# Fourth block-scale row and the FFN residual output step moved onto the Vector engine, with their semaphores regrouped

A Trainium2 kernel in raw Bass, reviewed for correctness before it was run.

## The reference

~~~python
import numpy as np
import jax
import jax.numpy as jnp
def _softmax(x, axis=-1):
    return jax.nn.softmax(x, axis=axis)
def _gelu(x):
    return jax.nn.gelu(x, approximate=True)
def _silu(x):
    return jax.nn.silu(x)
def _sigmoid(x):
    return jax.nn.sigmoid(x)
def _layernorm(x, axis=-1, eps=1e-05):
    m = jnp.mean(x, axis=axis, keepdims=True)
    v = jnp.var(x, axis=axis, keepdims=True)
    return (x - m) / jnp.sqrt(v + eps)
def _scatter_add(tgt, idx, src, axis=0):
    return tgt.at[idx].add(src)
def _segment_sum(src, seg, n):
    return jax.ops.segment_sum(src, seg, n)
kernel_name = 'mk_xattn_ffn_d1_seqx_r4_a66b46'
def setup_inputs(seed: int=0):
    np.random.seed(seed)
    _w = jnp.asarray
    def _rec_inputs():
        import jax
        import jax.numpy as jnp
        _rk = jax.random.key(seed)
        x = 7.22e-05 + 1 * jax.random.normal(jax.random.fold_in(_rk, 1), (2, 1024, 256), jnp.float32)
        _lenS = 1024 - jax.random.randint(jax.random.fold_in(_rk, 7), (2,), 0, max(1, 1024 // 4) + 1, jnp.int32)
        _lenS2 = 154 - jax.random.randint(jax.random.fold_in(_rk, 8), (2,), 0, max(1, 154 // 4) + 1, jnp.int32)
        _ctx_1024P = jax.random.normal(jax.random.fold_in(_rk, 11), (2, 16, 256), jnp.float32)
        _ctx_1024c = jax.random.dirichlet(jax.random.fold_in(_rk, 511), 0.3 * jnp.ones((16,), jnp.float32), (2, 154))
        _ctx_1024t = jnp.einsum('bsk,bkd->bsd', _ctx_1024c, _ctx_1024P)
        _ctx_1024t = _ctx_1024t * jax.lax.rsqrt(jnp.mean(jnp.square(_ctx_1024t)) + 1e-12) * 0.953939
        ctx_1024 = 4.13588e-05 + 0.999923 * (_ctx_1024t + 0.3 * jax.random.normal(jax.random.fold_in(_rk, 611), (2, 154, 256), jnp.float32))
        return (x, ctx_1024)
    x, ctx_1024 = _rec_inputs()
    def _L0_xattn_setup():
        import jax, jax.numpy as jnp
        import numpy as np
        B, N, D = (4, 512, 256)
        H, DK, DV = (16, 64, 64)
        key = jax.random.key(seed)
        ks = jax.random.split(key, 8)
        s = 0.03
        return {'query': jax.random.normal(ks[0], (B, N, D), jnp.float32), 'key': jax.random.normal(ks[1], (B, N, D), jnp.float32), 'value': jax.random.normal(ks[2], (B, N, D), jnp.float32), 'proj_q': jax.random.normal(ks[3], (H, D, DK), jnp.float32) * s, 'bias_q': jnp.zeros((1, H, 1, DK), jnp.float32), 'proj_k': jax.random.normal(ks[4], (H, D, DK), jnp.float32) * s, 'bias_k': jnp.zeros((1, H, 1, DK), jnp.float32), 'proj_v': jax.random.normal(ks[5], (H, D, DV), jnp.float32) * s, 'bias_v': jnp.zeros((1, H, 1, DV), jnp.float32), 'w_out': jax.random.normal(ks[6], (D, H * DV), jnp.float32) * s}
    _L0_xattn_all = _L0_xattn_setup()
    _L0_xattn_in = {k: v for k, v in _L0_xattn_all.items() if k in ('proj_q', 'bias_q', 'proj_k', 'bias_k', 'proj_v', 'bias_v', 'w_out')}
    del _L0_xattn_all
    def _L0_ffn_setup():
        import jax, jax.numpy as jnp
        import numpy as np
        BLOCK = 16
        _GRID = jnp.array([0.0, 0.5, 1.0, 1.5, 2.0, 3.0, 4.0, 6.0], dtype=jnp.float32)
        _MID = jnp.array([0.25, 0.75, 1.25, 1.75, 2.5, 3.5, 5.0], dtype=jnp.float32)
        def fp4_quant_dequant(x):
            shape = x.shape
            xb = x.reshape(shape[:-1] + (shape[-1] // BLOCK, BLOCK))
            scale = jnp.max(jnp.abs(xb), axis=-1, keepdims=True) / 6.0
            scale = jnp.maximum(scale, jnp.float32(1e-12))
            xn = xb / scale
            idx = jnp.searchsorted(_MID, jnp.abs(xn))
            q = _GRID[idx] * jnp.sign(xn) * scale
            return q.reshape(shape)
        def fp4_linear(x, w):
            xq = fp4_quant_dequant(x)
            wq = fp4_quant_dequant(w)
            return jnp.einsum('bsk,nk->bsn', xq, wq)
        key = jax.random.key(seed)
        k1, k2, k3, k4 = jax.random.split(key, 4)
        H, I = (256, 704)
        x = jax.random.normal(k1, (4, 1024, H), dtype=jnp.float32)
        w_gate = jax.random.normal(k2, (I, H), dtype=jnp.float32) * 0.02
        w_up = jax.random.normal(k3, (I, H), dtype=jnp.float32) * 0.02
        w_down = jax.random.normal(k4, (H, I), dtype=jnp.float32) * 0.02
        return {'x': x, 'w_gate': w_gate, 'w_up': w_up, 'w_down': w_down}
    _L0_ffn_all = _L0_ffn_setup()
    _L0_ffn_in = {k: v for k, v in _L0_ffn_all.items() if k in ('w_gate', 'w_up', 'w_down')}
    del _L0_ffn_all
    return {'x': x, 'ctx_1024': ctx_1024, 'L0_xattn_proj_q': _L0_xattn_in['proj_q'], 'L0_xattn_bias_q': _L0_xattn_in['bias_q'], 'L0_xattn_proj_k': _L0_xattn_in['proj_k'], 'L0_xattn_bias_k': _L0_xattn_in['bias_k'], 'L0_xattn_proj_v': _L0_xattn_in['proj_v'], 'L0_xattn_bias_v': _L0_xattn_in['bias_v'], 'L0_xattn_w_out': _L0_xattn_in['w_out'], 'L0_ffn_w_gate': _L0_ffn_in['w_gate'], 'L0_ffn_w_up': _L0_ffn_in['w_up'], 'L0_ffn_w_down': _L0_ffn_in['w_down']}
def reference(x, ctx_1024, L0_xattn_proj_q, L0_xattn_bias_q, L0_xattn_proj_k, L0_xattn_bias_k, L0_xattn_proj_v, L0_xattn_bias_v, L0_xattn_w_out, L0_ffn_w_gate, L0_ffn_w_up, L0_ffn_w_down):
    import jax
    import jax.numpy as jnp
    def _L0_xattn_ref(query, key, value, proj_q, bias_q, proj_k, bias_k, proj_v, bias_v, w_out):
        import jax, jax.numpy as jnp
        import numpy as np
        B, N, D = (4, 512, 256)
        H, DK, DV = (16, 64, 64)
        scale = jnp.sqrt(jnp.asarray(proj_q.shape[-1], query.dtype))
        q = jnp.einsum('bnd,hdk->bhnk', query, proj_q) + bias_q
        k = jnp.einsum('bnd,hdk->bhnk', key, proj_k) + bias_k
        v = jnp.einsum('bnd,hdv->bhnv', value, proj_v) + bias_v
        logits = jnp.einsum('bhqk,bhnk->bhqn', q, k) / scale
        attn = jax.nn.softmax(logits, axis=-1)
        heads = jnp.einsum('bhqn,bhnv->bhqv', attn, v)
        hid = jnp.transpose(heads, (0, 2, 1, 3)).reshape(heads.shape[0], heads.shape[2], -1)
        return hid @ w_out.T
    def _L0_ffn_ref(x, w_gate, w_up, w_down):
        import jax, jax.numpy as jnp
        import numpy as np
        BLOCK = 16
        _GRID = jnp.array([0.0, 0.5, 1.0, 1.5, 2.0, 3.0, 4.0, 6.0], dtype=jnp.float32)
        _MID = jnp.array([0.25, 0.75, 1.25, 1.75, 2.5, 3.5, 5.0], dtype=jnp.float32)
        def fp4_quant_dequant(x):
            shape = x.shape
            xb = x.reshape(shape[:-1] + (shape[-1] // BLOCK, BLOCK))
            scale = jnp.max(jnp.abs(xb), axis=-1, keepdims=True) / 6.0
            scale = jnp.maximum(scale, jnp.float32(1e-12))
            xn = xb / scale
            idx = jnp.searchsorted(_MID, jnp.abs(xn))
            q = _GRID[idx] * jnp.sign(xn) * scale
            return q.reshape(shape)
        def fp4_linear(x, w):
            xq = fp4_quant_dequant(x)
            wq = fp4_quant_dequant(w)
            return jnp.einsum('bsk,nk->bsn', xq, wq)
        gate = fp4_linear(x, w_gate)
        y = fp4_linear(x, w_up)
        h = jax.nn.silu(gate) * y
        return fp4_linear(h, w_down)
    x = x + _L0_xattn_ref(_layernorm(x, axis=-1), ctx_1024, ctx_1024, L0_xattn_proj_q, L0_xattn_bias_q, L0_xattn_proj_k, L0_xattn_bias_k, L0_xattn_proj_v, L0_xattn_bias_v, L0_xattn_w_out)
    x = x + _L0_ffn_ref(_layernorm(x, axis=-1), L0_ffn_w_gate, L0_ffn_w_up, L0_ffn_w_down)
    return x
_drawn_inputs = setup_inputs
def setup_inputs(seed=0):
    import zlib
    import numpy as np
    out = dict(_drawn_inputs(seed))
    spreads = {'L0_xattn_bias_q': (0.0, 0.8),
     'L0_xattn_bias_k': (0.0, 0.8),
     'L0_xattn_bias_v': (0.0, 0.1)}
    factors = {'L0_xattn_proj_q': 2.876, 'L0_xattn_proj_k': 2.821}
    for name, (base, spread) in spreads.items():
        noise = np.random.default_rng([zlib.crc32(name.encode()), seed]).standard_normal(out[name].shape)
        drawn = base * np.exp(spread * noise) if base else spread * noise
        out[name] = jnp.asarray(drawn.astype(out[name].dtype))
    for name, factor in factors.items():
        out[name] = (out[name] * factor).astype(out[name].dtype)
    return out
~~~

## The kernel before

This version passed the check below.

Parts that the change does not touch are left out, as marked.

~~~python
from contextlib import ExitStack
import numpy as np
import concourse.bass as bass
from concourse import mybir
ALU = mybir.AluOpType
ACT = mybir.ActivationFunctionType
AX = mybir.AxisListType
F32 = mybir.dt.float32
F16 = mybir.dt.float16
I32 = mybir.dt.int32
P = 128
B, N, D = 2, 1024, 256
L = 154
H, DK = 16, 64
F = 704
BLOCK = 16
EPS = 1e-5
NEWTON = 3
LN_STEPS = 10 + 3 * NEWTON
KC = D // P
STEPS = N // P
PAIRS = H // 2
PW = 2 * L
QUADS = PAIRS // 2
QW = 2 * PW
SC = H * L
CHUNKS = -(-SC // P)
SCP = CHUNKS * P
GROUPS = CHUNKS // 4
W1 = 2 * F
W1T = W1 // P
GU = F // 2
FC = -(-F // P)
FP_ = FC * P
WALL = W1T * D + KC * F
W_STEPS = 6
WSLICE = WALL // W_STEPS
WS = 16.0
VWS = 1.0 / 16.0
VW_SCALE = WS * WS * VWS
LOGIT = 1.0 / (WS * WS * DK ** 0.5)
FS = 32.0
HS = 16.0
TURN_LAG = 3
DOWN_LAG = 4
MAGIC = 1.5 * 2.0 ** 22
SIXTH = float(np.float32(1) / np.float32(6))
BELOW = 1.0 - 2.0 ** -24
GRID = 2.0 ** 22
def shift(i, s, d):
    return i + (s + d) // 2, (s + d) % 2
def peeled(i, n):
    return isinstance(i, int) and i == n
def last_tile(i, s):
    return peeled(i, STEPS - 1) and s == 1
def exists(i):
    return not isinstance(i, int) or 0 <= i < STEPS
def wait(eng, sem, value):
    if not isinstance(value, int) or value > 0:
        eng.wait_ge(sem, value)
def step_of(t):
    return t // 2, t % 2
def steps(eng, body, first=1, last=STEPS - 1):
# ... lines 64 to 69 left out
def xattn_ffn_kernel(nc, x, ctx_in, proj_q, bias_q, proj_k, bias_k, proj_v, bias_v, w_out,
                     w_gate, w_up, w_down, out):
    with ExitStack() as ctx:
        def sb(name, shape, dt):
            return ctx.enter_context(nc.sbuf_tensor(name, shape, dt))
        def sem(name):
            return ctx.enter_context(nc.semaphore(name))
# ... lines 77 to 79 left out
        kT_h = sb("kT_h", [P, B, PAIRS, L], F16)
        kT_l = sb("kT_l", [P, B, PAIRS, L], F16)
        vw = sb("vw", [P, B, CHUNKS, 2 * D], F16)
        wot_h = sb("wot_h", [P, PAIRS, D], F16)
        wot_l = sb("wot_l", [P, PAIRS, D], F16)
        wffn = sb("wffn", [P, WALL], F32)
        ident = sb("ident", [P, P], F32)
        biasT = sb("biasT", [P, 3 * PAIRS], F32)
        stats = sb("stats", [P, B * STEPS, 6], F32)
        ln = sb("ln", [P, 11, B * STEPS], F32)
        MEAN, RSTD, MINUS_MEAN = 8, 9, 10
        xn = sb("xn", [P, B, D], F32)
        xnT_h = sb("xnT_h", [P, KC, B * P], F16)
        xnT_l = sb("xnT_l", [P, KC, B * P], F16)
        negmax = sb("negmax", [P, 2, H], F32)
        ebias = sb("ebias", [P, 2, H], F32)
        rsum = sb("rsum", [P, 2, H], F32)
        rinv = sb("rinv", [P, 2, H], F32)
        below = sb("below", [P, 1], F32)
        unused = sb("unused", [P, 2], F32)
        bias_rows = sb("bias_rows", [3 * PAIRS, P], F32)
        RAW = H * KC * DK
        arena = sb("arena", [P, 6 * RAW], F32)
        raw = {n: arena[:, j * RAW:(j + 1) * RAW] for j, n in enumerate("qkvo")}
        arena16 = arena[:, 4 * RAW:6 * RAW].bitcast(F16)
        wk_h, wk_l, wv_h, wv_l = (arena16[:, j * RAW:(j + 1) * RAW].rearrange("p (c n) -> p c n", c=KC)
                                  for j in range(4))
        q_h, q_l = (raw["q"].bitcast(F16)[:, j * RAW:(j + 1) * RAW]
# ... lines 108 to 113 left out
        wtmp = [arena[:, QT0 + j * WSLICE:QT0 + (j + 1) * WSLICE] for j in range(2)]
        wtmp.append(sb("wtmp2", [P, WSLICE], F32)[:, :])
        arena2 = sb("arena2", [P, 4 * B * SCP], F16)
        vbd_h, vbd_l = (arena2[:, j * 2 * B * SCP:(j + 1) * 2 * B * SCP]
# ... lines 118 to 147 left out
        ps = ctx.enter_context(nc.psum_tensor("ps", [P, 8, 512], F32))
        T_BANK, O_BANK, Q_BANK = 4, 6, 7
        HT_BANK, D_BANK, XT_BANK = 4, 6, 7
        RING = 6
# ... lines 152 to 160 left out
        q_mm, q_high, q_low = sem("q_mm"), sem("q_high"), sem("q_low")
        scored, max_done, ebias_ready = sem("scored"), sem("max_done"), sem("ebias_ready")
        exp_done, rinv_ready, normed = sem("exp_done"), sem("rinv_ready"), sem("normed")
        pt_mm, pt_high, pt_low = sem("pt_mm"), sem("pt_high"), sem("pt_low")
        mixed, x1_ready = sem("mixed"), sem("x1_ready")
        wscaled, wvalued, wpower = sem("wscaled"), sem("wvalued"), sem("wpower")
        wmagic, wgrid = sem("wmagic"), sem("wgrid")
        wq_round, wq_done = sem("wq_round"), sem("wq_done")
        wt_mm, wt_high, wt_low, pad2_zero = sem("wt_mm"), sem("wt_high"), sem("wt_low"), sem("pad2_zero")
        xcentred, xnormed, xscaled, xvalued, xlowered = sem("xcentred"), sem("xnormed"), sem("xscaled"), sem("xvalued"), sem("xlowered")
        xmagic, xsummed, xgrid, xq_done = sem("xmagic"), sem("xsummed"), sem("xgrid"), sem("xq_done")
        xqt_mm, xqt_high, xqt_low = sem("xqt_mm"), sem("xqt_high"), sem("xqt_low")
        gu_mm, silu_done, hid_ready = sem("gu_mm"), sem("silu_done"), sem("hid_ready")
        hscaled, hlowered, hvalued = sem("hscaled"), sem("hlowered"), sem("hvalued")
        hmagic, hsummed, hgrid, hq_done = sem("hmagic"), sem("hsummed"), sem("hgrid"), sem("hq_done")
        hq_last = sem("hq_last")
        LAST_STEPS = 6
        ht_mm, ht_high, ht_low = sem("ht_mm"), sem("ht_high"), sem("ht_low")
        down_mm, y_copied, y_ready = sem("down_mm"), sem("y_copied"), sem("y_ready")
        stored = [sem("stored0"), sem("stored1")]
        J_BIAS = 0
        J_CTX = 1
        J_K = J_CTX + KC
        J_WO = J_K + PAIRS
        J_V = J_WO + PAIRS // 2
        J_VW = J_V + PAIRS
        J_END = J_VW + B * CHUNKS // 2
        WT_JOBS = [("w1", c, j) for c in range(KC) for j in range(0, W1T, 4)] + \
# ... lines 189 to 194 left out
        def wt_bank(n):
            return n % 4 if n < W1_JOBS else HT_BANK + n % 2
        def ht_bank(i, s):
            from_end = 2 * STEPS - (2 * i + s) if isinstance(i, int) else 0
# ... lines 199 to 209 left out
        def pairs_of(c):
            return [p for p in range(PAIRS) if PW * p < P * (c + 1) and PW * (p + 1) > P * c]
        def spread(v):
            return v.unsqueeze(2).to_broadcast([P, v.shape[1], BLOCK])
        def blocks(v):
            return v.rearrange("p (b e) -> p b e", e=BLOCK)
        def both(v):
            return v.rearrange("p s n -> p (s n)")
        def by_chunk(name):
# ... lines 219 to 227 left out
        def _(sp):
# ... lines 229 to 236 left out
            for b in range(B):
                sp.dma_start(xs[:, b, 0], x[b, 0:P]).then_inc(ld_x0, 16)
            sp.dma_start(raw["o"].rearrange("p (r n) -> p r n", r=KC),
                         w_out.rearrange("(r p) n -> p r n", p=P)).then_inc(ld_o, 16)
            load_proj("v", proj_v, ld_v)
            for b in range(B):
                sp.dma_start(xs[:, b, 1:], x[b, P:N].rearrange("(i p) d -> p i d", p=P)).then_inc(ld_x, 16)
            load_proj("q", proj_q, ld_q)
            full, rest = F // P, F % P
# ... lines 246 to 250 left out
            def store(i):
                for s in range(B):
                    wait(sp, y_ready, 2 * i + s + 1)
                    sp.dma_start(out[s, bass.ds(i * P, P), :], y[:, s, :]).then_inc(stored[s], 16)
            with sp.Fori(0, STEPS) as i:
                store(i)
            for s in range(B):
                sp.wait_ge(stored[s], 16 * STEPS)
        @block.tensor
        def _(pe):
# ... lines 261 to 264 left out
            def free(n):
                before = [m for m in range(n) if bank_of(m) == bank_of(n)]
                if before:
                    wait(pe, job_low, before[-1] + 1)
            pe.wait_ge(ident_ready, 1)
            pe.wait_ge(ld_bias, 48)
# ... lines 271 to 308 left out
            def turn_x(i):
                pe.wait_ge(xn_ready, i + 1)
                wait(pe, q_low, QUADS * i)
                v = xn[:, :, :].rearrange("p s (d c) -> p s c d", c=KC)
                for c in range(KC):
# ... lines 314 to 316 left out
            def query(i, j):
# ... lines 318 to 321 left out
                else:
                    wait(pe, q_low, j - 1)
                for k in range(2):
                    p = 2 * j + k
# ... lines 326 to 329 left out
            def score(i, s, j):
                n = QUADS * (2 * i + s) + j
                if s == 0:
                    pe.wait_ge(q_low, QUADS * i + j + 1)
                wait(pe, exp_done, n - 1)
                for k in range(2):
                    p = 2 * j + k
# ... lines 337 to 342 left out
            def turn_p(i, s, g):
                pe.wait_ge(normed, QUADS * (2 * i + s) + last_quad(g) + 1)
                wait(pe, pt_low, GROUPS * (2 * i + s) + g - 1)
                for k in range(4):
                    last = pe.transpose(ps[:, T_BANK + (s + g) % 2, k * P:(k + 1) * P],
                                        prob[:, s, g * 512 + k * P:g * 512 + (k + 1) * P], ident[:, :])
                last.then_inc(pt_mm, 1)
            def mix(i, s, g):
                if g == 0:
                    wait(pe, x1_ready, 2 * i + s)
                pe.wait_ge(pt_low, GROUPS * (2 * i + s) + g + 1)
                for k in range(4):
# ... lines 355 to 417 left out
            def turn_xq(i, s):
                t = 2 * i + s
                pe.wait_ge(xq_done, i + 1)
                wait(pe, xqt_low, t)
                for c in range(KC):
                    last = pe.transpose(ps[:, XT_BANK, c * P:(c + 1) * P], xq[:, s, c * P:(c + 1) * P], ident[:, :])
                last.then_inc(xqt_mm, 1)
            def gate_up(i, s):
                t = 2 * i + s
                pe.wait_ge(xqt_low, t + 1)
                wait(pe, hid_ready, t)
                for m in range(4):
                    for c in range(KC):
# ... lines 431 to 434 left out
            def turn_h(i, s):
                t = 2 * i + s
                if last_tile(i, s):
                    pe.wait_ge(hq_last, LAST_STEPS)
                else:
                    pe.wait_ge(hq_done, t + 1)
                if ht_bank(i, s) == HT_BANK:
                    wait(pe, ht_low, t - 2 if last_tile(i, s) else t)
                else:
                    pe.wait_ge(hid_ready, 2 * STEPS)
                for c in range(FC):
                    last = pe.transpose(ps[:, ht_bank(i, s) + c // 4, (c % 4) * P:(c % 4 + 1) * P],
                                        hq[:, s, c * P:(c + 1) * P], ident[:, :])
                last.then_inc(ht_mm, 1)
            def down(i, s):
                t = 2 * i + s
                pe.wait_ge(ht_low, t + 1)
                wait(pe, y_copied, t)
                for c in range(FC):
                    last = three(ps[:, D_BANK, 0:D], hT_h[:, s, c * P:(c + 1) * P], hT_l[:, s, c * P:(c + 1) * P],
                                 wdT[:, c, 0:D], wdT[:, c, D:2 * D], c == 0, c == FC - 1)
                last.then_inc(down_mm, 1)
            def ffn(i):
                for s in range(B):
                    turned, summed = shift(i, s, -TURN_LAG), shift(i, s, -DOWN_LAG)
                    gate_up(i, s)
                    if not (peeled(i, 0) and s == 0) and exists(shift(i, s, 1)[0]): turn_xq(*shift(i, s, 1))
                    if peeled(i, 0): turn_weights(down_jobs(s))
                    if peeled(i, 2) and s == 0: pe.wait_ge(wt_low, len(WT_JOBS))
                    if exists(summed[0]): down(*summed)
                    if exists(turned[0]): turn_h(*turned)
            turn_xq(0, 0)
# ... lines 467 to 480 left out
        def _(act):
            def split_proj(name, high, scale):
                for c in range(KC):
                    act.activation(heads_of(high, c), by_chunk(name)[:, c], ACT.Copy, scale=scale).then_inc(w_high, 1)
            for c in range(KC):
                act.wait_ge(job_mm, J_CTX + c + 1)
                act.activation(cT_h[:, c], bank(J_CTX + c)[:, 0:B * L], ACT.Copy).then_inc(job_high, 1)
            act.wait_ge(ld_k, 16)
            split_proj("k", wk_h, WS)
# ... lines 490 to 507 left out
            for j in range(PAIRS // 2):
                act.wait_ge(job_mm, J_WO + j + 1)
                act.activation(wot_h[:, 2 * j:2 * j + 2].rearrange("p a d -> p (a d)"), bank(J_WO + j),
                               ACT.Copy, scale=WS).then_inc(job_high, 1)
            def x_high(i):
                act.wait_ge(xt_mm, i + 1)
                act.activation(xnT_h[:, :, :].rearrange("p c t -> p (c t)"), ps[:, Q_BANK, :], ACT.Copy).then_inc(xt_high, 1)
            x_high(0)
            act.wait_ge(vbd_zero, 1)
# ... lines 517 to 521 left out
            def vw_high(n):
                b, j = divmod(n - J_VW, CHUNKS // 2)
                act.wait_ge(job_mm, n + 1)
                act.activation(vw[:, b, 2 * j:2 * j + 2, 0:D], bank(n).rearrange("p (k d) -> p k d", k=2), ACT.Copy,
                               scale=VWS).then_inc(job_high, 1)
            def q_high_part(i, j):
                act.wait_ge(q_mm, QUADS * i + j + 1)
# ... lines 529 to 541 left out
            def p_high(i, s, g):
                t = 2 * i + s
                act.wait_ge(pt_mm, GROUPS * t + g + 1)
                wait(act, mixed, GROUPS * (t - 1) + g + 1)
                act.activation(pT[:, 0, g, :], ps[:, T_BANK + (s + g) % 2, :], ACT.Copy).then_inc(pt_high, 1)
            def weights_high(jobs):
                for n in jobs:
# ... lines 549 to 559 left out
            def magnitude_h(i, s):
                v, _, m = h_tmp[s]
                act.wait_ge(hvalued, 2 * i + s + 1)
                act.activation(m, v, ACT.Abs, scale=GRID).then_inc(hmagic, 1)
            def magnitude_x(i):
                v, _, m = x_tmp
                act.wait_ge(xvalued, i + 1)
                act.activation(m, v, ACT.Abs, scale=GRID).then_inc(xmagic, 1)
            def normal_x(i):
                wait(act, xvalued, i)
                for s in range(B):
                    last = act.activation(xnorm[:, s], xs[:, s, bass.ds(i, 1), :].rearrange("p o d -> p (o d)"),
                                          ACT.Identity, bias=ln[:, MINUS_MEAN, bass.ds(s * STEPS + i, 1)])
                last.then_inc(xcentred, 1)
                act.wait_ge(xcentred, i + 1)
                for s in range(B):
                    last = act.activation(xnorm[:, s], xnorm[:, s], ACT.Copy,
                                          scale=ln[:, RSTD, bass.ds(s * STEPS + i, 1)])
                last.then_inc(xnormed, 1)
            def xq_high(i, s):
                act.wait_ge(xqt_mm, 2 * i + s + 1)
                act.activation(xnT_h[:, :, s * P:(s + 1) * P], ps[:, XT_BANK, 0:D].rearrange("p (c t) -> p c t", c=KC),
                               ACT.Copy, scale=-1.0).then_inc(xqt_high, 1)
            def attention(i):
                n = i + 1
# ... lines 585 to 610 left out
            steps(act, attention)
            def silu_gate(i, s):
                act.wait_ge(gu_mm, 2 * i + s + 1)
                act.activation(silu.rearrange("p (m n) -> p m n", m=2), ps[:, 0:2, 0:GU], ACT.Silu,
                               scale=1.0 / FS).then_inc(silu_done, 1)
            def h_high(i, s):
                act.wait_ge(ht_mm, 2 * i + s + 1)
                act.activation(hT_h[:, s], ht_banks(i, s),
                               ACT.Copy, scale=-HS).then_inc(ht_high, 1)
            def y_copy(i, s):
                act.wait_ge(down_mm, 2 * i + s + 1)
                wait(act, stored[s], 16 * i)
                act.activation(y[:, s], ps[:, D_BANK, 0:D], ACT.Copy, scale=1.0 / (HS * FS)).then_inc(y_copied, 1)
            def ffn(i):
                for s in range(B):
                    turned, summed = shift(i, s, -TURN_LAG), shift(i, s, -DOWN_LAG)
                    if s == 0 and exists(i + 1): magnitude_x(i + 1)
                    silu_gate(i, s)
                    if not (peeled(i, 0) and s == 0) and exists(shift(i, s, 1)[0]): xq_high(*shift(i, s, 1))
                    if peeled(i, 0): weights_high(down_jobs(s))
                    if exists(shift(i, s, -1)[0]): magnitude_h(*shift(i, s, -1))
                    if exists(turned[0]): h_high(*turned)
                    if exists(summed[0]): y_copy(*summed)
                    if peeled(i, 2) and s == 1: act.wait_ge(ln_step, 4 * LN_STEPS)
                    if s == 0 and exists(i + 2): normal_x(i + 2)
            xq_high(0, 0)
            normal_x(1)
            xq_high(0, 1)
            act.activation(unused[:, 1:2], biasT[:, 0:1], ACT.Silu)
            act.wait_ge(pad2_zero, 1)
            steps(act, ffn, first=3, last=STEPS - 2)
            last = 2 * STEPS - 1
            h_high(*step_of(last - 2))
            y_copy(*step_of(last - 3))
            act.wait_ge(down_mm, last - 2)
            h_high(*step_of(last - 1))
            y_copy(*step_of(last - 2))
            act.wait_ge(down_mm, last - 1)
            h_high(*step_of(last))
            y_copy(*step_of(last - 1))
            y_copy(*step_of(last))
        @block.vector
        def _(dve):
            dve.wait_ge(job_mm, J_BIAS + 1)
            dve.tensor_scalar(biasT[:, :], bank(J_BIAS)[:, 0:3 * PAIRS], WS, None, ALU.mult).then_inc(bias_ready, 1)
            dve.wait_ge(bias_ready, 1)
            dve.tensor_scalar(ln[:, 7, 0:1], biasT[:, 0:1], 1.0, None, ALU.mult).then_inc(job_low, 1)
            for c in range(KC):
                dve.wait_ge(job_high, c + 1)
                dve.tensor_tensor(cT_l[:, c], bank(J_CTX + c)[:, 0:B * L], cT_h[:, c], ALU.subtract).then_inc(job_low, 1)
# ... lines 661 to 669 left out
            def layernorm(t0, t1, base, parts=range(2 + NEWTON)):
                st = stats[:, :, :].rearrange("p (b t) k -> p k b t", b=B)[:, :, :, t0:t1]
                r = [ln[:, j].rearrange("p (b t) -> p b t", b=B)[:, :, t0:t1] for j in range(11)]
                step = [base + (0 if parts[0] == 0 else 8 if parts[0] == 1 else 10 + 3 * (parts[0] - 2))]
                def done(ins, last=True):
                    ins.then_inc(ln_step, 1)
                    step[0] += 1
# ... lines 677 to 744 left out
            def row_max(i, s, j):
# ... lines 746 to 748 left out
                dve.tensor_reduce(negmax[:, s, 4 * j:4 * j + 4].rearrange("p (k u) -> p u k", k=2), v, AX.X, ALU.max,
                                  negate=True).then_inc(max_done, 1)
                dve.wait_ge(max_done, n)
                dve.tensor_scalar(ebias[:, s, 4 * j:4 * j + 4], negmax[:, s, 4 * j:4 * j + 4], LOGIT, None,
                                  ALU.mult).then_inc(ebias_ready, 1)
            def inverse(i, s, j):
                dve.wait_ge(exp_done, QUADS * (2 * i + s) + j + 1)
                dve.reciprocal(rinv[:, s, 4 * j:4 * j + 4], rsum[:, s, 4 * j:4 * j + 4]).then_inc(rinv_ready, 1)
            def p_low(i, s, g):
                dve.wait_ge(pt_high, GROUPS * (2 * i + s) + g + 1)
                dve.tensor_tensor(pT[:, 1, g, :], ps[:, T_BANK + (s + g) % 2, :], pT[:, 0, g, :],
                                  ALU.subtract).then_inc(pt_low, 1)
            def add_attention(i, s):
                t = 2 * i + s + 1
                xv = xs[:, s, bass.ds(i, 1), :].rearrange("p o d -> p (o d)")
                dve.wait_ge(mixed, GROUPS * t)
                dve.scalar_tensor_tensor(xv, ps[:, O_BANK, 0:D], 1.0 / VW_SCALE, xv, ALU.mult, ALU.add).then_inc(x1_ready, 1)
                dve.wait_ge(x1_ready, t)
                row_stats(s, i).then_inc(stats_done, 1)
            def block_scales(src, r, done, t):
                amax, scale, inv = r
                dve.tensor_reduce(amax, blocks(src), AX.X, ALU.max, apply_absolute_value=True).then_inc(done, 1)
                dve.wait_ge(done, 3 * t + 1)
                dve.tensor_scalar(scale, amax, SIXTH, 1e-12, ALU.mult, ALU.max).then_inc(done, 1)
                dve.wait_ge(done, 3 * t + 2)
                dve.reciprocal(inv, scale).then_inc(done, 1)
            def power(tmp, valued, done, t):
                v, e, _ = tmp
                dve.wait_ge(valued, t + 1)
                dve.tensor_scalar(e.bitcast(I32), v.bitcast(I32), 0x7F800000, None, ALU.bitwise_and).then_inc(done, 1)
            def grid(tmp, done):
                v, e, m = tmp
                dve.scalar_tensor_tensor(e, v, BELOW, m, ALU.mult, ALU.add).then_inc(done, 1)
            def to_grid(tmp, valued, powered, magic_done, done, t):
                power(tmp, valued, powered, t)
                dve.wait_ge(powered, t + 1)
                dve.tensor_scalar(tmp[2], tmp[1], 1.0, MAGIC, ALU.max, ALU.mult).then_inc(magic_done, 1)
                dve.wait_ge(magic_done, t + 1)
                grid(tmp, done)
            def weights_value(i):
                dve.wait_ge(wscaled, 3 * i + 3)
                dve.tensor_tensor(blocks(wtmp[0]), blocks(wffn[:, bass.ds(i * WSLICE, WSLICE)]), spread(blk_w[:, 2]),
                                  ALU.mult).then_inc(wvalued, 1)
            def weights_to_grid(i):
                to_grid(wtmp, wvalued, wpower, wmagic, wgrid, i)
            def weights_low(jobs):
                for n in jobs:
                    kind, c, j0 = WT_JOBS[n]
                    dve.wait_ge(wt_high, n + 1)
                    o = ps[:, wt_bank(n), :]
                    if kind == "w1":
                        w = min(4, W1T - j0) * P
                        last = dve.scalar_tensor_tensor(w1_l[:, c, j0 * P:j0 * P + w], o[:, 0:w], FS,
                                                        w1_h[:, c, j0 * P:j0 * P + w], ALU.mult, ALU.subtract)
                    else:
                        for k in range(2):
                            m = min(P, F - (j0 + k) * P)
                            last = dve.scalar_tensor_tensor(wdT[0:m, j0 + k, D:2 * D], o[0:m, k * D:(k + 1) * D], FS,
                                                            wdT[0:m, j0 + k, 0:D], ALU.mult, ALU.subtract)
                    last.then_inc(wt_low, 1)
            def scales_x(i):
                wait(dve, xq_done, i)
                dve.wait_ge(xnormed, i + 1)
                block_scales(both(xnorm), [blk_x[:, r] for r in range(3)], xscaled, i)
            def minus_grid(tmp, summed, done, t):
                v, _, m = tmp
                dve.scalar_tensor_tensor(v, m, 1.5 * GRID, v, ALU.max, ALU.add).then_inc(summed, 1)
                dve.wait_ge(summed, t + 1)
                dve.scalar_tensor_tensor(v, m, 1.5 * GRID, v, ALU.max, ALU.subtract).then_inc(done, 1)
            def grid_x(i):
                dve.wait_ge(xmagic, i + 1)
                minus_grid(x_tmp, xsummed, xgrid, i)
            def xq_low(i, s):
                dve.wait_ge(xqt_high, 2 * i + s + 1)
                dve.scalar_tensor_tensor(xnT_l[:, :, s * P:(s + 1) * P], ps[:, XT_BANK, 0:D].rearrange("p (c t) -> p c t", c=KC),
                                         -1.0, xnT_h[:, :, s * P:(s + 1) * P], ALU.mult, ALU.subtract).then_inc(xqt_low, 1)
            def attention(i):
                n = i + 1
                for s in range(B):
                    ni, ns = shift(i, s, 1)
                    for g in range(GROUPS):
                        if s == 0 and g == 0 and exists(n): normalise_x(n)
# ... lines 831 to 886 left out
            xq_low(0, 0)
            add_attention(STEPS - 1, 1)
            scales_x(1)
            xq_low(0, 1)
            def hidden(i, s):
                t = 2 * i + s
                dve.wait_ge(silu_done, t + 1)
                dve.scalar_tensor_tensor(hid[:, s].rearrange("p (m n) -> p m n", m=2), ps[:, 2:4, 0:GU], 1.0 / FS,
                                         silu.rearrange("p (m n) -> p m n", m=2), ALU.mult, ALU.mult).then_inc(hid_ready, 1)
            def scales_h(i, s):
                t = 2 * i + s
                wait(dve, hq_done, t - 1)
                dve.wait_ge(hid_ready, t + 1)
                block_scales(hid[:, s], [blk_h[:, s, r] for r in range(3)], hscaled, t)
            def grid_h(i, s):
                dve.wait_ge(hmagic, 2 * i + s + 1)
                minus_grid(h_tmp[s], hsummed, hgrid, 2 * i + s)
            def quantise_last(i, s):
                v, e, m = h_tmp[s]
                t = 2 * i + s
                def then(ins, n):
                    ins.then_inc(hq_last, 1)
                    dve.wait_ge(hq_last, n)
                dve.wait_ge(hq_done, t - 1)
                dve.wait_ge(hscaled, 3 * t + 3)
                then(dve.tensor_tensor(blocks(v), blocks(hid[:, s]), spread(blk_h[:, s, 2]), ALU.mult), 1)
                then(dve.tensor_scalar(e.bitcast(I32), v.bitcast(I32), 0x7F800000, None, ALU.bitwise_and), 2)
                then(dve.tensor_scalar(m, e, 1.0, MAGIC, ALU.max, ALU.mult), 3)
                then(dve.scalar_tensor_tensor(e, v, BELOW, m, ALU.mult, ALU.add), 4)
                dve.wait_ge(ht_mm, t - 1)
                then(dve.tensor_tensor(e, m, e, ALU.subtract), 5)
                then(dve.tensor_tensor(blocks(hq[:, s, 0:F]), blocks(e), spread(blk_h[:, s, 1]), ALU.mult), LAST_STEPS)
            def h_low(i, s):
                dve.wait_ge(ht_high, 2 * i + s + 1)
                dve.scalar_tensor_tensor(hT_l[:, s], ht_banks(i, s), -HS, hT_h[:, s], ALU.mult, ALU.subtract).then_inc(ht_low, 1)
            def ffn(i):
                for s in range(B):
                    if s == 0 and exists(i + 1): grid_x(i + 1)
                    hidden(i, s)
                    if not (peeled(i, 0) and s == 0) and exists(shift(i, s, 1)[0]): xq_low(*shift(i, s, 1))
                    scales_h(i, s)
                    if peeled(i, 0): weights_low(down_jobs(s))
                    if s == 1 and exists(i + 2): scales_x(i + 2)
                    if peeled(i, 0) and s == 0:
                        dve.wait_ge(stats_done, 4 * STEPS)
                        layernorm(W_STEPS, STEPS, 3 * LN_STEPS)
                    if last_tile(i, s): h_low(*shift(i, s, -TURN_LAG))
                    if exists(shift(i, s, -1)[0]): grid_h(*shift(i, s, -1))
                    if last_tile(i, s):
                        h_low(*shift(i, s, -2))
                    elif exists(shift(i, s, -TURN_LAG)[0]):
                        h_low(*shift(i, s, -TURN_LAG))
                    if last_tile(i, s): quantise_last(i, s)
            steps(dve, ffn, first=2, last=STEPS - 2)
            for t in range(2 * STEPS - 2, 2 * STEPS):
                h_low(*step_of(t))
        @block.gpsimd
        def _(pool):
            pool.memset(below[:, :], BELOW)
            pool.memset(ident[:, :], 0.0).then_inc(ident_zero, 1)
            pool.wait_ge(ident_zero, 1)
            pool.affine_select(out=ident[:, :], in_=ident[:, :], compare_op=ALU.not_equal, fill=1.0, base=0,
                               pattern=[[-1, P]], channel_multiplier=1).then_inc(ident_ready, 1)
            for j in range(2):
                pool.memset(arena2[:, j * 2 * B * SCP:(j + 1) * 2 * B * SCP].bitcast(F32), 0.0).then_inc(vbd_zero, 1)
            for n, name, high, low in ((1, "v", wv_h, wv_l), (2, "q", wq_h, wq_l)):
                pool.wait_ge(w_scaled, n)
                for c in range(KC):
                    pool.wait_ge(w_high, KC * n + c + 1)
                    last = pool.tensor_tensor(heads_of(low, c), by_chunk(name)[:, c], heads_of(high, c), ALU.subtract)
                last.then_inc(w_low, 1)
            pool.wait_ge(job_mm, J_VW)
            pool.memset(prob[:, :, SC:SCP], 0.0).then_inc(pad_zero, 1)
            def norm(i, s, j):
                pool.wait_ge(rinv_ready, QUADS * (2 * i + s) + j + 1)
                v = prob[:, s, j * QW:(j + 1) * QW].rearrange("p (h n) -> p h n", h=4)
                pool.tensor_tensor(v, v, rinv[:, s, 4 * j:4 * j + 4].unsqueeze(2).to_broadcast([P, 4, L]),
                                   ALU.mult).then_inc(normed, 1)
            def value(v, src, r, scaled, lowered, valued, t):
                pool.wait_ge(scaled, 3 * t + 3)
                pool.tensor_tensor(r[3], r[2], below[:, :].to_broadcast([P, r[2].shape[1]]), ALU.mult).then_inc(lowered, 1)
                pool.wait_ge(lowered, t + 1)
                pool.tensor_tensor(blocks(v), blocks(src), spread(r[3]), ALU.mult).then_inc(valued, 1)
            def value_x(i):
                value(x_tmp[0], both(xnorm), [blk_x[:, r] for r in range(4)], xscaled, xlowered, xvalued, i)
            def round_x(i):
                wait(pool, xqt_mm, 2 * i)
                pool.wait_ge(xgrid, i + 1)
                pool.tensor_tensor(blocks(both(xq)), blocks(x_tmp[0]), spread(blk_x[:, 1]), ALU.mult).then_inc(xq_done, 1)
            for j in range(QUADS):
                norm(0, 0, j)
            def attention(i):
                for s in range(B):
                    ni, ns = shift(i, s, 1)
                    for j in range(QUADS):
                        if exists(ni): norm(ni, ns, j)
                    if s == 1 and not (isinstance(i, int) and i >= W_STEPS):
                        pool.wait_ge(wgrid, i + 1)
                        pool.tensor_tensor(wtmp[1], wtmp[1], wtmp[2], ALU.subtract).then_inc(wq_round, 1)
                        pool.wait_ge(wq_round, i + 1)
                        pool.tensor_tensor(blocks(wffn[:, bass.ds(i * WSLICE, WSLICE)]), blocks(wtmp[1]), spread(blk_w[:, 1]),
                                           ALU.mult).then_inc(wq_done, 1)
            pool.wait_ge(job_mm, J_END)
            pool.memset(wdT[:, FC - 1, :].bitcast(F32), 0.0)
            pool.memset(hq[:, :, F:FP_], 0.0).then_inc(pad2_zero, 1)
            steps(pool, attention, last=W_STEPS)
            value_x(0)
            round_x(0)
            value_x(1)
            def value_h(i, s):
                t = 2 * i + s
                value(h_tmp[s][0], hid[:, s], [blk_h[:, s, r] for r in range(4)], hscaled, hlowered, hvalued, t)
            def round_h(i, s):
                t = 2 * i + s
                wait(pool, ht_mm, t - 1)
                pool.wait_ge(hgrid, t + 1)
                pool.tensor_tensor(blocks(hq[:, s, 0:F]), blocks(h_tmp[s][0]), spread(blk_h[:, s, 1]), ALU.mult).then_inc(hq_done, 1)
            def add_x1(i, s):
                pool.wait_ge(y_copied, 2 * i + s + 1)
                pool.tensor_tensor(y[:, s], y[:, s], xs[:, s, bass.ds(i, 1), :].rearrange("p o d -> p (o d)"),
                                   ALU.add).then_inc(y_ready, 1)
            def ffn(i):
                for s in range(B):
                    if s == 0 and exists(i + 1): round_x(i + 1)
                    if not last_tile(i, s): value_h(i, s)
                    if s == 1 and exists(i + 2): value_x(i + 2)
                    if exists(shift(i, s, -1)[0]): round_h(*shift(i, s, -1))
                    if exists(shift(i, s, -DOWN_LAG)[0]): add_x1(*shift(i, s, -DOWN_LAG))
            steps(pool, ffn, first=2, last=STEPS - 2)
            for t in range(2 * STEPS - DOWN_LAG, 2 * STEPS):
                add_x1(*step_of(t))
_INS = ['x', 'ctx_1024', 'L0_xattn_proj_q', 'L0_xattn_bias_q', 'L0_xattn_proj_k', 'L0_xattn_bias_k',
        'L0_xattn_proj_v', 'L0_xattn_bias_v', 'L0_xattn_w_out', 'L0_ffn_w_gate', 'L0_ffn_w_up', 'L0_ffn_w_down']
def kernel(**inputs):
    import numpy as _np
    import concourse.bacc as _bacc
    from concourse import mybir as _mybir
    from concourse.bass_utils import run_bass_kernel_spmd as _run
    nc = _bacc.Bacc("TRN2", target_bir_lowering=False, num_devices=1)
    arrays, args = {}, []
    for name in _INS:
        a = _np.ascontiguousarray(inputs[name])
        arrays[f"in_{name}_dram"] = a
        args.append(nc.dram_tensor(f"in_{name}_dram", a.shape, _mybir.dt.from_np(a.dtype), kind="ExternalInput").ap())
    args.append(nc.dram_tensor("out_dram", (B, N, D), _mybir.dt.float32, kind="ExternalOutput").ap())
# ... lines 1032 to 1035 left out
~~~

## The change

The change takes small work off GpSimd and ScalarE in the FFN phase. The slightly lowered reciprocal used for fp4 rounding is now produced on the Vector engine as a fourth step of `lowered_scales`, so Pool's `value` needs only one multiply per tile. The down-projection result is scaled, added to the residual and written to `y` by one Vector instruction reading PSUM. This replaces a ScalarE copy followed by a Pool add, and drops `xlowered`, `hlowered` and `y_copied`.

~~~diff
--- before.py
+++ after.py
@@ -94,9 +94,10 @@
         negmax = sb("negmax", [P, 2, H], F32)
         ebias = sb("ebias", [P, 2, H], F32)
         rsum = sb("rsum", [P, 2, H], F32)
         rinv = sb("rinv", [P, 2, H], F32)
-        below = sb("below", [P, 1], F32)
+        least = sb("least", [P, F // BLOCK], F32)
+        zeros = sb("zeros", [P, F // BLOCK], F32)
         unused = sb("unused", [P, 2], F32)
         bias_rows = sb("bias_rows", [3 * PAIRS, P], F32)
         RAW = H * KC * DK
         arena = sb("arena", [P, 6 * RAW], F32)
@@ -166,18 +167,18 @@
         wscaled, wvalued, wpower = sem("wscaled"), sem("wvalued"), sem("wpower")
         wmagic, wgrid = sem("wmagic"), sem("wgrid")
         wq_round, wq_done = sem("wq_round"), sem("wq_done")
         wt_mm, wt_high, wt_low, pad2_zero = sem("wt_mm"), sem("wt_high"), sem("wt_low"), sem("pad2_zero")
-        xcentred, xnormed, xscaled, xvalued, xlowered = sem("xcentred"), sem("xnormed"), sem("xscaled"), sem("xvalued"), sem("xlowered")
+        xcentred, xnormed, xscaled, xvalued = sem("xcentred"), sem("xnormed"), sem("xscaled"), sem("xvalued")
         xmagic, xsummed, xgrid, xq_done = sem("xmagic"), sem("xsummed"), sem("xgrid"), sem("xq_done")
         xqt_mm, xqt_high, xqt_low = sem("xqt_mm"), sem("xqt_high"), sem("xqt_low")
         gu_mm, silu_done, hid_ready = sem("gu_mm"), sem("silu_done"), sem("hid_ready")
-        hscaled, hlowered, hvalued = sem("hscaled"), sem("hlowered"), sem("hvalued")
+        hscaled, hvalued = sem("hscaled"), sem("hvalued")
         hmagic, hsummed, hgrid, hq_done = sem("hmagic"), sem("hsummed"), sem("hgrid"), sem("hq_done")
         hq_last = sem("hq_last")
         LAST_STEPS = 6
         ht_mm, ht_high, ht_low = sem("ht_mm"), sem("ht_high"), sem("ht_low")
-        down_mm, y_copied, y_ready = sem("down_mm"), sem("y_copied"), sem("y_ready")
+        down_mm, y_ready = sem("down_mm"), sem("y_ready")
         stored = [sem("stored0"), sem("stored1")]
         J_BIAS = 0
         J_CTX = 1
         J_K = J_CTX + KC
@@ -448,9 +449,9 @@
                 last.then_inc(ht_mm, 1)
             def down(i, s):
                 t = 2 * i + s
                 pe.wait_ge(ht_low, t + 1)
-                wait(pe, y_copied, t)
+                wait(pe, y_ready, t)
                 for c in range(FC):
                     last = three(ps[:, D_BANK, 0:D], hT_h[:, s, c * P:(c + 1) * P], hT_l[:, s, c * P:(c + 1) * P],
                                  wdT[:, c, 0:D], wdT[:, c, D:2 * D], c == 0, c == FC - 1)
                 last.then_inc(down_mm, 1)
@@ -616,12 +617,8 @@
             def h_high(i, s):
                 act.wait_ge(ht_mm, 2 * i + s + 1)
                 act.activation(hT_h[:, s], ht_banks(i, s),
                                ACT.Copy, scale=-HS).then_inc(ht_high, 1)
-            def y_copy(i, s):
-                act.wait_ge(down_mm, 2 * i + s + 1)
-                wait(act, stored[s], 16 * i)
-                act.activation(y[:, s], ps[:, D_BANK, 0:D], ACT.Copy, scale=1.0 / (HS * FS)).then_inc(y_copied, 1)
             def ffn(i):
                 for s in range(B):
                     turned, summed = shift(i, s, -TURN_LAG), shift(i, s, -DOWN_LAG)
                     if s == 0 and exists(i + 1): magnitude_x(i + 1)
@@ -629,9 +626,8 @@
                     if not (peeled(i, 0) and s == 0) and exists(shift(i, s, 1)[0]): xq_high(*shift(i, s, 1))
                     if peeled(i, 0): weights_high(down_jobs(s))
                     if exists(shift(i, s, -1)[0]): magnitude_h(*shift(i, s, -1))
                     if exists(turned[0]): h_high(*turned)
-                    if exists(summed[0]): y_copy(*summed)
                     if peeled(i, 2) and s == 1: act.wait_ge(ln_step, 4 * LN_STEPS)
                     if s == 0 and exists(i + 2): normal_x(i + 2)
             xq_high(0, 0)
             normal_x(1)
@@ -640,16 +636,12 @@
             act.wait_ge(pad2_zero, 1)
             steps(act, ffn, first=3, last=STEPS - 2)
             last = 2 * STEPS - 1
             h_high(*step_of(last - 2))
-            y_copy(*step_of(last - 3))
             act.wait_ge(down_mm, last - 2)
             h_high(*step_of(last - 1))
-            y_copy(*step_of(last - 2))
             act.wait_ge(down_mm, last - 1)
             h_high(*step_of(last))
-            y_copy(*step_of(last - 1))
-            y_copy(*step_of(last))
         @block.vector
         def _(dve):
             dve.wait_ge(job_mm, J_BIAS + 1)
             dve.tensor_scalar(biasT[:, :], bank(J_BIAS)[:, 0:3 * PAIRS], WS, None, ALU.mult).then_inc(bias_ready, 1)
@@ -771,8 +763,18 @@
                 dve.wait_ge(done, 3 * t + 1)
                 dve.tensor_scalar(scale, amax, SIXTH, 1e-12, ALU.mult, ALU.max).then_inc(done, 1)
                 dve.wait_ge(done, 3 * t + 2)
                 dve.reciprocal(inv, scale).then_inc(done, 1)
+            def lowered_scales(src, r, done, t):
+                amax, scale, inv, lowered = r
+                n = amax.shape[1]
+                dve.tensor_reduce(amax, blocks(src), AX.X, ALU.max, apply_absolute_value=True).then_inc(done, 1)
+                dve.wait_ge(done, 4 * t + 1)
+                dve.scalar_tensor_tensor(scale, amax, SIXTH, least[:, 0:n], ALU.mult, ALU.max).then_inc(done, 1)
+                dve.wait_ge(done, 4 * t + 2)
+                dve.reciprocal(inv, scale).then_inc(done, 1)
+                dve.wait_ge(done, 4 * t + 3)
+                dve.scalar_tensor_tensor(lowered, inv, BELOW, zeros[:, 0:n], ALU.mult, ALU.add).then_inc(done, 1)
             def power(tmp, valued, done, t):
                 v, e, _ = tmp
                 dve.wait_ge(valued, t + 1)
                 dve.tensor_scalar(e.bitcast(I32), v.bitcast(I32), 0x7F800000, None, ALU.bitwise_and).then_inc(done, 1)
@@ -808,9 +810,9 @@
                     last.then_inc(wt_low, 1)
             def scales_x(i):
                 wait(dve, xq_done, i)
                 dve.wait_ge(xnormed, i + 1)
-                block_scales(both(xnorm), [blk_x[:, r] for r in range(3)], xscaled, i)
+                lowered_scales(both(xnorm), [blk_x[:, r] for r in range(4)], xscaled, i)
             def minus_grid(tmp, summed, done, t):
                 v, _, m = tmp
                 dve.scalar_tensor_tensor(v, m, 1.5 * GRID, v, ALU.max, ALU.add).then_inc(summed, 1)
                 dve.wait_ge(summed, t + 1)
@@ -892,13 +894,19 @@
                 t = 2 * i + s
                 dve.wait_ge(silu_done, t + 1)
                 dve.scalar_tensor_tensor(hid[:, s].rearrange("p (m n) -> p m n", m=2), ps[:, 2:4, 0:GU], 1.0 / FS,
                                          silu.rearrange("p (m n) -> p m n", m=2), ALU.mult, ALU.mult).then_inc(hid_ready, 1)
+            def add_x1(i, s):
+                dve.wait_ge(down_mm, 2 * i + s + 1)
+                wait(dve, stored[s], 16 * i)
+                dve.scalar_tensor_tensor(y[:, s], ps[:, D_BANK, 0:D], 1.0 / (HS * FS),
+                                         xs[:, s, bass.ds(i, 1), :].rearrange("p o d -> p (o d)"),
+                                         ALU.mult, ALU.add).then_inc(y_ready, 1)
             def scales_h(i, s):
                 t = 2 * i + s
                 wait(dve, hq_done, t - 1)
                 dve.wait_ge(hid_ready, t + 1)
-                block_scales(hid[:, s], [blk_h[:, s, r] for r in range(3)], hscaled, t)
+                lowered_scales(hid[:, s], [blk_h[:, s, r] for r in range(4)], hscaled, t)
             def grid_h(i, s):
                 dve.wait_ge(hmagic, 2 * i + s + 1)
                 minus_grid(h_tmp[s], hsummed, hgrid, 2 * i + s)
             def quantise_last(i, s):
@@ -907,9 +915,9 @@
                 def then(ins, n):
                     ins.then_inc(hq_last, 1)
                     dve.wait_ge(hq_last, n)
                 dve.wait_ge(hq_done, t - 1)
-                dve.wait_ge(hscaled, 3 * t + 3)
+                dve.wait_ge(hscaled, 4 * t + 4)
                 then(dve.tensor_tensor(blocks(v), blocks(hid[:, s]), spread(blk_h[:, s, 2]), ALU.mult), 1)
                 then(dve.tensor_scalar(e.bitcast(I32), v.bitcast(I32), 0x7F800000, None, ALU.bitwise_and), 2)
                 then(dve.tensor_scalar(m, e, 1.0, MAGIC, ALU.max, ALU.mult), 3)
                 then(dve.scalar_tensor_tensor(e, v, BELOW, m, ALU.mult, ALU.add), 4)
@@ -929,21 +937,28 @@
                     if s == 1 and exists(i + 2): scales_x(i + 2)
                     if peeled(i, 0) and s == 0:
                         dve.wait_ge(stats_done, 4 * STEPS)
                         layernorm(W_STEPS, STEPS, 3 * LN_STEPS)
-                    if last_tile(i, s): h_low(*shift(i, s, -TURN_LAG))
+                    if last_tile(i, s):
+                        h_low(*shift(i, s, -TURN_LAG))
+                        add_x1(*shift(i, s, -DOWN_LAG))
                     if exists(shift(i, s, -1)[0]): grid_h(*shift(i, s, -1))
                     if last_tile(i, s):
                         h_low(*shift(i, s, -2))
-                    elif exists(shift(i, s, -TURN_LAG)[0]):
-                        h_low(*shift(i, s, -TURN_LAG))
-                    if last_tile(i, s): quantise_last(i, s)
+                        add_x1(*shift(i, s, -TURN_LAG))
+                        quantise_last(i, s)
+                    else:
+                        if exists(shift(i, s, -TURN_LAG)[0]): h_low(*shift(i, s, -TURN_LAG))
+                        if exists(shift(i, s, -DOWN_LAG)[0]): add_x1(*shift(i, s, -DOWN_LAG))
             steps(dve, ffn, first=2, last=STEPS - 2)
             for t in range(2 * STEPS - 2, 2 * STEPS):
                 h_low(*step_of(t))
+                add_x1(*step_of(t - 1))
+            add_x1(*step_of(2 * STEPS - 1))
         @block.gpsimd
         def _(pool):
-            pool.memset(below[:, :], BELOW)
+            pool.memset(least[:, :], 1e-12)
+            pool.memset(zeros[:, :], 0.0)
             pool.memset(ident[:, :], 0.0).then_inc(ident_zero, 1)
             pool.wait_ge(ident_zero, 1)
             pool.affine_select(out=ident[:, :], in_=ident[:, :], compare_op=ALU.not_equal, fill=1.0, base=0,
                                pattern=[[-1, P]], channel_multiplier=1).then_inc(ident_ready, 1)
@@ -961,15 +976,13 @@
                 pool.wait_ge(rinv_ready, QUADS * (2 * i + s) + j + 1)
                 v = prob[:, s, j * QW:(j + 1) * QW].rearrange("p (h n) -> p h n", h=4)
                 pool.tensor_tensor(v, v, rinv[:, s, 4 * j:4 * j + 4].unsqueeze(2).to_broadcast([P, 4, L]),
                                    ALU.mult).then_inc(normed, 1)
-            def value(v, src, r, scaled, lowered, valued, t):
-                pool.wait_ge(scaled, 3 * t + 3)
-                pool.tensor_tensor(r[3], r[2], below[:, :].to_broadcast([P, r[2].shape[1]]), ALU.mult).then_inc(lowered, 1)
-                pool.wait_ge(lowered, t + 1)
-                pool.tensor_tensor(blocks(v), blocks(src), spread(r[3]), ALU.mult).then_inc(valued, 1)
+            def value(v, src, lowered, scaled, valued, t):
+                pool.wait_ge(scaled, 4 * t + 4)
+                pool.tensor_tensor(blocks(v), blocks(src), spread(lowered), ALU.mult).then_inc(valued, 1)
             def value_x(i):
-                value(x_tmp[0], both(xnorm), [blk_x[:, r] for r in range(4)], xscaled, xlowered, xvalued, i)
+                value(x_tmp[0], both(xnorm), blk_x[:, 3], xscaled, xvalued, i)
             def round_x(i):
                 wait(pool, xqt_mm, 2 * i)
                 pool.wait_ge(xgrid, i + 1)
                 pool.tensor_tensor(blocks(both(xq)), blocks(x_tmp[0]), spread(blk_x[:, 1]), ALU.mult).then_inc(xq_done, 1)
@@ -994,28 +1007,21 @@
             round_x(0)
             value_x(1)
             def value_h(i, s):
                 t = 2 * i + s
-                value(h_tmp[s][0], hid[:, s], [blk_h[:, s, r] for r in range(4)], hscaled, hlowered, hvalued, t)
+                value(h_tmp[s][0], hid[:, s], blk_h[:, s, 3], hscaled, hvalued, t)
             def round_h(i, s):
                 t = 2 * i + s
                 wait(pool, ht_mm, t - 1)
                 pool.wait_ge(hgrid, t + 1)
                 pool.tensor_tensor(blocks(hq[:, s, 0:F]), blocks(h_tmp[s][0]), spread(blk_h[:, s, 1]), ALU.mult).then_inc(hq_done, 1)
-            def add_x1(i, s):
-                pool.wait_ge(y_copied, 2 * i + s + 1)
-                pool.tensor_tensor(y[:, s], y[:, s], xs[:, s, bass.ds(i, 1), :].rearrange("p o d -> p (o d)"),
-                                   ALU.add).then_inc(y_ready, 1)
             def ffn(i):
                 for s in range(B):
                     if s == 0 and exists(i + 1): round_x(i + 1)
                     if not last_tile(i, s): value_h(i, s)
                     if s == 1 and exists(i + 2): value_x(i + 2)
                     if exists(shift(i, s, -1)[0]): round_h(*shift(i, s, -1))
-                    if exists(shift(i, s, -DOWN_LAG)[0]): add_x1(*shift(i, s, -DOWN_LAG))
             steps(pool, ffn, first=2, last=STEPS - 2)
-            for t in range(2 * STEPS - DOWN_LAG, 2 * STEPS):
-                add_x1(*step_of(t))
 _INS = ['x', 'ctx_1024', 'L0_xattn_proj_q', 'L0_xattn_bias_q', 'L0_xattn_proj_k', 'L0_xattn_bias_k',
         'L0_xattn_proj_v', 'L0_xattn_bias_v', 'L0_xattn_w_out', 'L0_ffn_w_gate', 'L0_ffn_w_up', 'L0_ffn_w_down']
 def kernel(**inputs):
     import numpy as _np
~~~

## The check

The check is the build for the chip, then a run in the instruction-level simulator with its race detector on. The run must end, and the outputs must be finite and agree with the reference within bounds. The ways it can end:

A. it passes
B. a data race: two accesses to the same memory (SBUF, PSUM or DRAM) that nothing orders, a PSUM bank conflict among them
C. a semaphore race: a wait that different increments can meet, or an increment or clear that is not ordered with a wait and can change what the wait sees
D. deadlock or hang: instructions wait on each other for ever, whether the build finds the cycle, the simulator stops, or the run times out
E. NaN or inf turns up in an output or on the way
F. wrong values: finite, but they differ from the reference by more than the check allows
G. a read of memory that was never written or still holds another tile's data, or an access out of bounds
H. the build refuses the kernel: no space, an operand or instruction that the hardware rules do not allow, or a check of the builder such as low-precision accumulation
I. the chip stops the program with an error

## The review, before the run

**Tail schedule (most doubtful).** Tiles are t = 0..15. Vector step t ends with `h_low(t-3)`, `add_x1(t-4)`. PE step t runs `down(t-4)`, then `turn_h(t-3)`.
- `down(t-4)` needs `ht_low` t-3 and `y_ready` t-4. Both come from Vector step t-1, so the steady state has no cycle.
- At t = 15 Vector runs `h_low(12)`, `add_x1(11)`, `grid_h(14)`, `h_low(13)`, `add_x1(12)`, `quantise_last(15)`. `add_x1(12)` needs `down(12)`, whose inputs are `ht_low` 13 and `y_ready` 12, both already given.
- The PE tail is not shown. Only a `turn_h(15)` placed before `down(12)` would close a cycle, because `turn_h(15)` waits for `hq_last`. The down-then-turn order of the loop body makes that unlikely.
- The Vector tail `h_low(14)`, `add_x1(13)`, `h_low(15)`, `add_x1(14)`, `add_x1(15)` gives `y_ready` 14, 15, 16. `down(14)` and `down(15)` need 14 and 15.

**Reuse of `hT_h` after ScalarE lost its `down_mm` waits.** `h_high(t-3)` overwrites the slot that `down(t-5)` reads. It waits for `ht_mm`, raised by `turn_h(t-3)`, which PE issues after `down(t-4)`, so program order covers it. `h_high(13)` follows `down(11)` the same way. `h_high(14)` and `h_high(15)` keep `act.wait_ge(down_mm, last - 2)` = 13 and `last - 1` = 14, which are the counts they need. `hT_l` follows through `ht_high`.

**PSUM bank 6.** PE writes it in `down`; Vector reads it in `add_x1` after `down_mm` t+1. The next `down` waits `wait(pe, y_ready, t)`. ScalarE no longer touches it. The attention phase's last read of the bank is by Vector, well before `h_low(0)`, which gates `down(0)`.

**`y` and stores.** Vector writes after `wait(dve, stored[s], 16 * i)`; SP reads after `y_ready` 2i+s+1. Only one store per slot is in flight, so `stored[s]` cannot be met by mixed increments. Vector's loop starts at i = 2, so the first runtime wait value is 0, which is met at once.

**Scale semaphores.** `lowered_scales` gives four increments per call, with waits at 4t+1, 4t+2 and 4t+3 before each dependent step. Pool waits `4 * t + 4`. `quantise_last` also waits `4 * t + 4` = 64, which is 16 tiles × 4. The weights still use `block_scales` with `wscaled` at 3i+3.

**Row 3 of `blk_x` and `blk_h`.** It is now written by Vector and read by Pool. `scales_h(t)` waits for `hq_done` t-1, which is `round_h(t-2)`; Pool issues that after `value_h(t-2)`. `scales_x(i)` waits for `xq_done` i, after `value_x(i-1)`. Neither row is overwritten while being read.

**`least` and `zeros`.** Pool's memsets carry no increment of their own. They precede `ident_ready` in Pool order; PE waits for that before its jobs, and Vector starts with a wait for `job_mm`. The kernel already relies on an increment covering earlier work of the same engine: the `wdT` memset before `pad2_zero`. Widths are F/16 = 44 for h and 32 for x, so `least[:, 0:n]` stays inside 44 fully written columns.

**Residual read.** `xs` was written by Vector's `add_attention`, which is followed by `dve.wait_ge(x1_ready, t)`.

**Numerics.** max(amax·SIXTH, 1e-12) is unchanged. inv·BELOW + 0 rounds as the former product did. The scale 1/512 is a power of two, so `y` keeps its value.

**Build rules.** All operands start at partition 0, and `add_x1` has one PSUM input. The two tiles add 348 bytes per partition net. I put the allocations, hidden ones included, at roughly 190 KiB (an estimate, not a sum) against about 208 KiB usable (Trainium skill, "SBUF — State Buffer"), and the hidden ones leave a small doubt.

Least trust: `add_x1(12)` placed ahead of `quantise_last`, against the hidden PE tail.

A 86%, B 4%, C 1%, D 5%, E 0.5%, F 1%, G 0.5%, H 1.5%, I 0.5%

Forecast: A

## The result

The version passed the check. It also gave the right result on a Trainium2 chip.

## Which parts matter

Each of these was run through the same check:

- the change without its part at lines 179 to 623 (from `down_mm, y_copied, y_ready = sem("down_mm"), sem("y_copied"), sem("y_r`) of the kernel before: deadlocked ("DeadlockException: Deadlock detected! / simulate(): machine quiescent with 42 timeline(s) still parked — deadlock: /   core 0 I-1869: parked on DeviceAcquire { device: Engine { engine: PE, component: WAIT_STAGE }, role: OTHER, parts: DeviceParts { mask: 65535, mode: 0 } }")

## Why

The change holds because every order that ran through the removed ScalarE copy and Pool steps has a replacement. The one run with a part left out shows what happens when one wait is left on the old semaphore.

**Bank 6 hand-over.** PE's `down` writes bank `D_BANK` and Vector's `add_x1` reads it after `dve.wait_ge(down_mm, 2 * i + s + 1)`. The next `down` is held by `wait(pe, y_ready, t)`, and `add_x1` is now the only source of `y_ready`.

The run without lines 179 to 623 leaves this link on the old semaphore; a run with no wait there at all was not made. That part covers the `y_copied` declaration, the wait in `down` and the body of `y_copy`. The calls to `y_copy` lie beyond line 623 and stay deleted, so by reading `y_copied` has a waiter and no increment.

PE order is `down(0)`, `turn_h(1)`, `down(1)`, `turn_h(2)`. `down(0)` has wait value 0, which `wait` skips. `down(1)` waits for `y_copied` to reach 1, which nothing raises, so `turn_h(2)` is never issued. Vector stops at `h_low(2)`, which precedes `add_x1(1)` in its order, because `ht_high` 3 needs `turn_h(2)`. The run deadlocked with 42 timelines parked; the one printed waits on the PE wait stage.

**Order on Vector.** At step t, `h_low(t-3)` and `add_x1(t-4)` stand late. PE's `down(t-4)` needs `ht_low` t-3 and `y_ready` t-4, both raised by Vector's step t-1. In step 15, `add_x1(12)` stands before `quantise_last(15)`. Had the PE tail issued `turn_h(15)` before `down(12)`, `hq_last` would have closed a cycle. Those PE lines are left out; the pass shows the cycle is absent.

**`hT_h` reuse.** `y_copy` also made ScalarE wait for `down_mm`. Now `h_high(t-3)` is covered by `ht_mm`, since PE issues `turn_h(t-3)` after `down(t-5)`. The tail keeps `act.wait_ge(down_mm, last - 2)` and `act.wait_ge(down_mm, last - 1)`, which are 13 and 14 and protect the slots of tiles 12 and 13. Dropping them along with the copies next to them would leave only PE's tail order (not run).

**Four steps per call.** `lowered_scales` adds four increments to `xscaled` or `hscaled`, and the waits were rewritten to `4 * t + 4`. A leftover `3 * t + 3` in `value` would at tile 1 be met at 6, after only two of that tile's four steps, so Pool could read row 3 before that tile's values are written (not run). The weights keep `block_scales`, and their wait is still `3 * i + 3`.

**`least` and `zeros`.** `below` was read by Pool, which wrote it; the new constants are read by Vector. Pool writes them before the instruction that raises `ident_ready`, PE waits for that before its jobs, and Vector waits for `job_mm`. Both tiles have 44 columns, enough for widths 44 and 32.

**Numbers.** The maximum with 1e-12 and the product with `BELOW` are the same operations; adding 0.0 changes nothing, and 1/512 is exact. The check and the chip both agreed.

The evidence does not isolate the `least` ordering, the kept `down_mm` waits or the SBUF space left. It does not show any gain in speed.

## On a chip

A simulator pass leaves open whether silicon orders everything the model orders, for instance a Pool memset covered only by a later Pool instruction's increment. The Trainium skill's "GPSIMD Engine Reference" says each core starts its next instruction when its own share is finished, and that completion needs all eight cores, which supports that chain by inference. Here the version also gave the right result on a Trainium2 chip; that does not prove every possible timing.

## The review in hindsight

The forecast was right. The deciding step was the count along PE and Vector: "`down(t-4)` needs `ht_low` t-3 and `y_ready` t-4. Both come from Vector step t-1", carried on into the tail to `y_ready` 14, 15 and 16. The review also saw that deleting `y_copy` removed its `down_mm` waits from ScalarE. It found PE program order and the two kept waits in their place instead of assuming they were spare.

Two small flaws remain. It never stated that each deleted semaphore, `y_copied`, `xlowered` and `hlowered`, had lost both its increments and its waits; the part left out shows that a half-finished move of `y_copied` deadlocks. The figure "roughly 190 KiB" came without a sum. Its stated doubt, the PE tail before `quantise_last`, lay in lines left out above, and the low weight on D matched what could be seen.

## What to carry to other kernels

When a step moves to another engine, list for each semaphore it raised every remaining wait, and check that the wait and the increment moved together; a wait left without its increment deadlocked here. Then list what the deleted step ordered as a side effect, such as the reuse of an operand buffer, and find the line that orders it now. Where the number of increments per call changes, recompute every wait on that semaphore with real values, the peeled last trip included.
